# A change to a kernel

A Trainium2 kernel in raw Bass for eight cores. Each change is traced through the code before it is run; then its result is given, and at the end why.

## The inputs

From the reference program:

~~~python
kernel_name = 'mk_seq_preln_d1_jaxref_2048_480d27'
~~~

The reference program's inputs, by name, type and shape, before any split over the cores:

~~~text
L0_attn_u: float32 [1, 8192, 2048]
L0_attn_A_factors: float32 [8, 2, 2]
L0_attn_W_b_rank: float32 [2048, 64]
L0_attn_W_b_state: float32 [64, 256]
L0_attn_W_c_rank: float32 [256, 64]
L0_attn_W_c_model: float32 [64, 2048]
L0_attn_D_vec: float32 [2048]
L0_ffn_gate_w: int32 [8192, 2048]
L0_ffn_gate_scale: float32 [8192]
L0_ffn_up_w: int32 [8192, 2048]
L0_ffn_up_scale: float32 [8192]
L0_ffn_down_w: int32 [2048, 8192]
L0_ffn_down_scale: float32 [2048]
~~~

## The kernel

This version passes the check below. Parts that the changes do not touch are left out, as marked.

~~~python
import numpy as np
import concourse.bass as bass
import concourse.mybir as mybir
from concourse.bass_utils import run_bass_kernel_spmd
from contextlib import ExitStack
F32 = mybir.dt.float32
BF16 = mybir.dt.bfloat16
F16 = mybir.dt.float16
U8 = mybir.dt.uint8
AF = mybir.ActivationFunctionType
ALU = mybir.AluOpType
NCORE = 8
T = 1024
H = 512
KC = 16
D = 2048
NG = 4
NP = 8
UG = 3 * NP
NU = NG * UG
WB = NP * 128
NX = 8
NR = 3
NW = 3
EPS = 1e-5
LAG = 7
def build_nc():
    nc = bass.Bass("TRN2", target_bir_lowering=False)
    u_in = nc.dram_tensor("u_in", [D, T], F32, kind="ExternalInput")
    w_d = nc.dram_tensor("w_d", [NU, 128, 4 * WB], U8, kind="ExternalInput")
    wbr_d = nc.dram_tensor("wbr_d", [128, KC * 64], F32, kind="ExternalInput")
    wcmt_d = nc.dram_tensor("wcmt_d", [128, KC * 64], F32, kind="ExternalInput")
    wbs_d = nc.dram_tensor("wbs_d", [64, 256], F32, kind="ExternalInput")
    wcr_d = nc.dram_tensor("wcr_d", [128, 128], F32, kind="ExternalInput")
    wcm_d = nc.dram_tensor("wcm_d", [64, D], F32, kind="ExternalInput")
    dv_d = nc.dram_tensor("dv_d", [128, KC], F32, kind="ExternalInput")
    dvr_d = nc.dram_tensor("dvr_d", [1, D], F32, kind="ExternalInput")
    af_d = nc.dram_tensor("af_d", [1, 32], F32, kind="ExternalInput")
    gsc_d = nc.dram_tensor("gsc_d", [128, 64], F32, kind="ExternalInput")
    usc_d = nc.dram_tensor("usc_d", [128, 64], F32, kind="ExternalInput")
    dsc_d = nc.dram_tensor("dsc_d", [128, KC], F32, kind="ExternalInput")
    out_d = nc.dram_tensor("out_d", [D, T], F32, kind="ExternalOutput")
    ctx = ExitStack()
    sb = lambda name, shape, dt: ctx.enter_context(nc.sbuf_tensor(name, shape, dt))
    sem = lambda name: ctx.enter_context(nc.semaphore(name))
    with nc.sbuf_tensor("xln", [128, KC * T], BF16) as xln:
# ... lines 47 to 49 left out
    sbe = lambda name, shape, dt: early.enter_context(nc.sbuf_tensor(name, shape, dt))
    with nc.sbuf_tensor("xu", [128, 3 * T], F16) as xu:
# ... lines 52 to 57 left out
    xt = sb("xt", [128, 3 * NP * H], F16)
# ... lines 59 to 69 left out
    with nc.sbuf_tensor("x_sb", [128, KC * T], F32) as x_sb:
        pass
    hb = sb("hb", [128, 7 * NP * H], BF16)
    sg_sb = sb("sg_sb", [128, 4 * H], F32)
    early = ExitStack()
    with nc.sbuf_tensor("wt_sb", [128, 8 * 64], BF16) as wt_sb:
# ... lines 76 to 92 left out
    ts_sb = (ts0, ts1)
    raw_sb = [sb(f"raw{i}", [128, 4 * WB], U8) for i in range(NR)]
    gs_sb = sb("gs_sb", [128, 64], F32)
# ... lines 96 to 103 left out
    dvq = sb("dvq", [128, KC], F32)
    dsum = sb("dsum", [128, 2], F32)
    ndm = sb("ndm", [128, 2], F32)
    st6 = sb("st6", [128, 8 * 35], F32)
    sm = sb("sm", [128, 12 * 8], F32)
    rcol = sb("rcol", [128, 3 * 8], BF16)
    t3x = sb("t3x", [128, T], BF16)
    t3w = sb("t3w", [65, D], BF16)
    zx = sb("zx", [65, T], BF16)
    r1b = sb("r1b", [128, T], BF16)
    xs = sb("xs", [128, T], F32)
    eps_sb = sb("eps_sb", [128, 1], F32)
    n128 = sb("n128", [128, 1], F32)
    bank = [ctx.enter_context(nc.psum_tensor(f"bank{i}", [128, T], F32)) for i in range(4)]
    PA, PQ, PX, PS = bank
    Y = (PX, PS)
    PB = ((bank[0][:, 0:H], bank[0][:, H:T], bank[1][:, 0:H], bank[1][:, H:T]),
# ... lines 121 to 200 left out
    xt_done = sem("xt_done")
    conv0 = [sem("conv0_0"), sem("conv0_1")]
    conv = sem("conv")
    s_done = sem("s_done")
    std_half = sem("std_half")
    std_gate = sem("std_gate")
    std_up = sem("std_up")
    std_silu = sem("std_silu")
    p1_mm = sem("p1_mm")
    p6_mm = sem("p6_mm")
    p7_mm = sem("p7_mm")
    p5_mm = sem("p5_mm")
    p2_mm = sem("p2_mm")
    p4_mm = sem("p4_mm")
    p3_mm = sem("p3_mm")
    p1_cp = sem("p1_cp")
    u2_done = sem("u2_done")
    u3_done = sem("u3_done")
    c22_done = sem("c22_done")
    c21_done = sem("c21_done")
    c12_done = sem("c12_done")
    c11_rd = sem("c11_rd")
    silu_done = sem("silu_done")
    h_done = sem("h_done")
    t_done = sem("t_done")
# ... lines 226 to 233 left out
    def xk(k, lo=0, hi=T):
        return x_sb[:, k * T + lo:k * T + hi]
    def tile8(a):
        return a.rearrange("p (t c) -> p t c", t=8)
    def sm8(i):
        return sm[:, i * 8:(i + 1) * 8]
    def res_chunk(n):
        gr, what, j = unit(n)
        ci = NP * gr + j - 1
        return ci if what == 0 and 0 <= ci < KC else None
    def xlnk(k, lo=0, hi=T):
        return xln[:, k * T + lo:k * T + hi]
    def xhk(k):
        return xh[:, k * T:(k + 1) * T]
    def half(hh):
        return hh * H, (hh + 1) * H
    def unit(n):
        gr, i = divmod(n + 2, UG)
        if i < 2 * NP:
            return gr, i % 2, i // 2
        return gr, 2, i - 2 * NP
    def c11_count(n):
        gr, what, j = unit(n)
        return 2 * NP * gr + (NP if what == 2 else 0) + j
    def pair_tiles(gr, j):
        return 2 * NP * gr + j, 2 * NP * gr + NP + j
    A11, A12, A22, S3, S1, S2, S4 = range(7)
    def wblk(n, b):
        return w_sb[(n + 2) % NW][:, b * WB:(b + 1) * WB]
    def wk(n, b, k):
        return w_sb[(n + 2) % NW][:, b * WB + k * 128:b * WB + (k + 1) * 128]
    B11, T3, B21, B22, T1, T2, T4 = range(7)
    def hk(b, j):
        return hb[:, (b * NP + j) * H:(b * NP + j + 1) * H]
    def xk16(b, k):
        if b < T1:
            o = ((b // 2) * NP + k) * T + (b % 2) * H
            return xh[:, o:o + H]
        o = ((b - T1) * NP + k) * H
        return xt[:, o:o + H]
    def xall(b):
        if b < T1:
            v = xh[:, (b // 2) * NP * T:(b // 2 + 1) * NP * T]
            v = v.rearrange("p (k s) -> p k s", s=T)
            return v[:, :, (b % 2) * H:(b % 2 + 1) * H]
        v = xt[:, (b - T1) * NP * H:(b - T1 + 1) * NP * H]
        return v.rearrange("p (k s) -> p k s", s=H)
    C11, U2, P1, U3 = range(4)
    def ts(n, i):
        return ts_sb[n % 2][:, i * H:(i + 1) * H]
    def sg(i):
        return sg_sb[:, i * H:(i + 1) * H]
    with nc.Block() as blk:
        @blk.sync
        def _(y):
            y.dma_start(wbr_f[:, :], wbr_d[:, :]).then_inc(wbr_in, 16)
            per = KC // NX
            for q in range(NX):
                y.dma_start(x_v[:, per * q:per * (q + 1), :],
                            u_v[:, per * q:per * (q + 1), :]).then_inc(x_in[q], 16)
                if q == 0:
                    y.dma_start(wcm_f[:, :], wcmt_d[:, :]).then_inc(wcm_in, 16)
            for u in range(NR):
                y.dma_start(raw_sb[u][:, :], w_d[u, :, :]).then_inc(raw_in[u], 16)
            for c in range(KC):
                y.wait_ge(x_in[c * NX // KC], 16)
                y.dma_start(out_v[:, c, :], xk(c)).then_inc(x1_st, 16)
            y.dma_start(xs[:, :], u_v[:, 0, :]).then_inc(xs_in, 16)
            for u in range(NR, NU):
                if u < NR + 2:
                    y.wait_ge(conv0[u - NR], 4)
                else:
                    y.wait_ge(conv, 2 * (u - NR - 1))
                y.dma_start(raw_sb[u % NR][:, :], w_d[u, :, :]).then_inc(raw_in[u % NR], 16)
                ci = res_chunk(u - 6)
                if ci is not None and ci > 0:
                    y.wait_ge(res_st, 16 * ci)
                    y.dma_start(xs[:, :], u_v[:, ci, :]).then_inc(xs_in, 16)
            y.wait_ge(out_st[1], 32 * 4 * (NG - 1))
            y.wait_ge(h_done, 4 * NP * NG)
            for i in range(2):
                y.dma_start(sg_sb[:, 2 * i * H:2 * (i + 1) * H],
                            out_v[:, (i + 1) * NP - 1, :]).then_inc(last_in[i], 16)
            n = NU - 3
            y.wait_ge(c22_done, n + 1)
            y.dma_start(out_v[:, KC - 1, H:T], sg(3)).then_inc(last_st, 16)
            y.wait_ge(c11_rd, c11_count(n))
            y.dma_start(out_v[:, NP - 1, 0:H], sg(0)).then_inc(last_st, 16)
            y.wait_ge(c21_done, n + 1)
            y.dma_start(out_v[:, KC - 1, 0:H], sg(2)).then_inc(last_st, 16)
            y.wait_ge(c12_done, n + 1)
            y.dma_start(out_v[:, NP - 1, H:T], sg(1)).then_inc(last_st, 16)
            y.wait_ge(last_st, 64)
        @blk.gpsimd
        def _(g):
# ... lines 329 to 331 left out
            g.memset(rows[:, :], 0.0).then_inc(zero_set, 1)
            g.dma_start(gs_sb[:, :], gsc_d[:, :]).then_inc(scl_in, 16)
            g.dma_start(us_sb[:, :], usc_d[:, :]).then_inc(scl_in, 16)
            g.dma_start(ds_sb[:, :], dsc_d[:, :]).then_inc(scl_in, 16)
# ... lines 336 to 342 left out
            def butterfly(lvl):
                a, b = 1 << lvl, 128 >> lvl
                def v4(q):
                    return q[:, :].rearrange("p (a i b) -> p a i b", a=a, i=2, b=b)
                def fac(i):
                    col = lvl * 4 + 2 * i
                    f = af_sb[:, col:col + 2].unsqueeze(1).unsqueeze(3)
                    return f.to_broadcast([64, a, 2, b])
                src, dst, tmp = v4(qs[lvl % 2]), v4(qs[(lvl + 1) % 2]), v4(q2_sb)
                if lvl > 0:
                    g.wait_ge(bfly, 3 * lvl)
                g.tensor_mul(dst, src[:, :, 0:1, :].to_broadcast([64, a, 2, b]), fac(0)).then_inc(bfly, 1)
                g.tensor_mul(tmp, src[:, :, 1:2, :].to_broadcast([64, a, 2, b]), fac(1)).then_inc(bfly, 1)
                g.wait_ge(bfly, 3 * lvl + 2)
                g.tensor_add(dst, dst, tmp).then_inc(bfly, 1)
# ... lines 358 to 362 left out
            g.wait_ge(qt_mm, 1)
            g.memset(wt_sb[:, :], 0.0).then_inc(wt_zero, 1)
            g.wait_ge(raw_in[0], 16)
            for b in range(4):
                g.tensor_scalar_add(wblk(-2, b), raw_sb[0][:, b * WB:(b + 1) * WB],
                                    -128.0).then_inc(conv0[0], 1)
            g.wait_ge(x1_st, 16 * KC)
            for n in range(NU - 3):
                gr, what, c = unit(n)
                ci = res_chunk(n)
                if ci is not None:
                    if c == 0:
                        for i in range(2):
                            g.wait_ge(out_st[i], 32 * 4 * gr)
                    g.wait_ge(res_done, 2 * (ci + 1))
                    g.dma_start(out_v[:, ci, :], xs[:, :], accum_op=ALU.add).then_inc(res_st, 16)
                if what == 2:
                    if c == 0:
# ... lines 381 to 389 left out
            for i in range(2):
                g.wait_ge(out_st[i], 32 * (NG * NP // 2 - i))
        @blk.tensor
        def _(t):
            t.wait_ge(ones_set, 1)
            t.wait_ge(wbr_sum, 1)
            t.matmul(PS[:, 0:64], onesf[:, :], wsum[:, :], start=True, stop=True).then_inc(wbr_mm, 1)
            def wcm_mean():
                t.wait_ge(wcm_sum, 1)
                t.matmul(PS[:, H:H + 64], onesf[:, :], wsum[:, :],
                         start=True, stop=True).then_inc(wcm_mm, 1)
            def wdv_mean():
                t.wait_ge(dsum_done, 2)
                t.matmul(PS[:, 64:66], onesf[:, :], dsum[:, :],
                         start=True, stop=True).then_inc(dsum_mm, 1)
                t.wait_ge(wdv_sum, 1)
                t.matmul(PS[:, H + 64:H + 128], onesf[:, :], wsum[:, :],
                         start=True, stop=True).then_inc(wdv_mm, 1)
            def t3c_tiles(half_of):
                t.wait_ge(idents_cp, 2)
                t.wait_ge(wq1_done, 1)
                t.wait_ge(ndm_done, 1)
                t.wait_ge(wdv_cent, 1)
                if half_of > 0:
                    t.wait_ge(t3c_cp, half_of)
                for i in range(8):
                    k = 8 * half_of + i
                    mm = t.matmul(PS[0:64, i * 128:(i + 1) * 128], wb[:, k * 128 + 64:(k + 1) * 128],
                                  identb[:, :], start=True, stop=True)
                mm.then_inc(t3c_mm, 1)
            def gram():
                t.wait_ge(t3c_cp, 2)
                for k in range(KC):
                    w = wb[:, k * 128 + 64:(k + 1) * 128]
                    mm = t.matmul(PS[0:64, 0:64], w, w, start=(k == 0), stop=(k == KC - 1))
                mm.then_inc(m_mm, 1)
            def state_t():
                t.wait_ge(ident_set, 1)
                t.wait_ge(bfly, 24)
                t.matmul(PS[:, H:H + 64], q0_sb[:, 0:128], ident[0:64, 0:64],
                         start=True, stop=True)
                t.matmul(PS[:, H + 64:H + 128], q0_sb[:, 128:256], ident[0:64, 0:64],
                         start=True, stop=True).then_inc(qt_mm, 1)
            def state_g():
                t.wait_ge(att_in, 16)
                t.wait_ge(qt_cp, 1)
                t.matmul(PS[0:64, H:H + 64], qt_sb[:, 0:64], wcr_sb[:, 0:64],
                         start=True, stop=False)
                t.matmul(PS[0:64, H:H + 64], qt_sb[:, 64:128], wcr_sb[:, 64:128],
                         start=False, stop=True).then_inc(gw_mm, 1)
            def pass_b(k):
                for hh in range(2):
                    lo, hi = half(hh)
                    mm = t.matmul(PQ[:, lo:hi], wb[:, k * 128:(k + 1) * 128], xlnk(k, lo, hi),
                                  start=(k == 0), stop=(k == KC - 1))
                mm.then_inc(b_mm, 1)
# ... lines 446 to 485 left out
            for hh in range(2):
                lo, hi = half(hh)
                t.wait_ge(p1s_cp[hh], 1)
                t.matmul(PS[:, lo:hi], g_sb[:, :], p1_sb[:, lo:hi],
                         start=True, stop=True).then_inc(g_mm, 1)
            for k in range(KC - 5, KC):
                pass_b(k)
            for hh in range(2):
                lo, hi = half(hh)
                t.wait_ge(g2_cp[hh], 1)
                t.matmul(PQ[0:64, lo:hi], m_sb[:, :], g2_sb[0:64, lo:hi], start=False, stop=True,
                         skip_group_check=True).then_inc(mg_mm, 1)
            t.wait_ge(rowa_cp, 1)
            t.wait_ge(rowc_cp, 1)
# ... lines 500 to 508 left out
            def spread(ps, of, mm_sem):
                for i in range(8):
                    mm = t.matmul(ps[:, i * 128:(i + 1) * 128], of(i), identb[:, :],
                                  start=True, stop=True)
                    if i == 3:
                        mm.then_inc(mm_sem, 1)
                mm.then_inc(mm_sem, 1)
            def idle_work(n):
                for i in range(n):
                    t.matmul(PA[:, 0:H], identb[:, :], xlnk(i, 0, H), start=True, stop=True)
# ... lines 519 to 543 left out
            def std(k, u):
                for i in range(4):
                    lo, hi = half(i % 2)
                    b = (A11, A12, S3, A22)[2 * (i // 2) + k // NP]
                    mm = t.matmul(PB[u][i], wk(u - 2, b, k % NP), xh[:, k * T + lo:k * T + hi],
                                  start=(k == 0), stop=(k == KC - 1))
                    if k == KC - 1:
                        mm.then_inc((std_gate, std_up)[u], 1)
                return mm
# ... lines 553 to 566 left out
            for n in range(NU - 2):
                gr, what, j = unit(n)
                BA, BB, BC, BD = PB[n % 2]
                mv = hk if what == 2 else xk16
                fresh = what == 2 and j == 0
                t.wait_ge(conv, 2 * (n + 1))
                if n >= 2:
                    pgr, pwhat, pj = unit(n - 2)
                    if pwhat == 1:
                        t.wait_ge(h_done, 4 * (NP * pgr + pj) + 2)
                    else:
                        t.wait_ge(c11_rd, c11_count(n - 2))
                elif n == 0:
                    t.wait_ge(std_silu, 4)
                else:
                    t.wait_ge(h_done, 4)
                if fresh:
                    t.wait_ge(h_done, 4 * (NP * (gr + 1) - 1))
                for k in range(NP):
                    if fresh and k == NP - 1:
                        t.wait_ge(h_done, 4 * (NP * (gr + 1) - 1) + 2)
                    mm = t.matmul(BA, wk(n, A11, k), mv(B11, k), start=(k == 0), stop=(k == NP - 1))
                mm.then_inc(p1_mm, 1)
                t.wait_ge(s_done, 4 * n + 3)
                if n >= 2:
                    t.wait_ge(u2_done, n - 1)
                elif n == 0:
                    t.wait_ge(xt_done, 2)
                for d in (1, 2):
                    if n >= d and res_chunk(n - d) is not None:
                        t.wait_ge(res_rd, 2 * res_chunk(n - d) + d)
                if fresh:
                    t.wait_ge(t_done, 4 * (NP * (gr + 1) - 1))
                for k in range(NP):
                    if fresh and k == NP - 1:
                        t.wait_ge(t_done, 4 * (NP * (gr + 1) - 1) + 3)
                    mm = t.matmul(BB, wk(n, S2, k), mv(T2, k), start=(k == 0), stop=(k == NP - 1))
                mm.then_inc(p6_mm, 1)
                if n >= 2:
                    t.wait_ge(c21_done, n - 1)
                elif n == 0:
                    t.wait_ge(xt_done, 3)
                for k in range(NP):
                    mm = t.matmul(BD, wk(n, S3, k), mv(T3, k), start=(k == 0), stop=(k == NP - 1))
                mm.then_inc(p7_mm, 1)
                if n >= 2:
                    t.wait_ge(c12_done, n - 1)
                for k in range(NP):
                    mm = t.matmul(BC, wk(n, S1, k), mv(T1, k), start=(k == 0), stop=(k == NP - 1))
                mm.then_inc(p5_mm, 1)
                t.wait_ge(p1_cp, n + 1)
                for k in range(NP):
                    mm = t.matmul(BA, wk(n, A12, k), mv(B21, k), start=False, stop=(k == NP - 1),
                                  skip_group_check=True)
                mm.then_inc(p2_mm, 1)
                ci = res_chunk(n)
                if ci is not None:
                    if n == 0:
                        t.wait_ge(t3w_in, 32)
                        t.wait_ge(zx_cp, 2)
                        t.wait_ge(h_done, 4)
                    t.wait_ge(u2_done, n + 1)
                    for hh in range(2):
                        lo, hi = half(hh)
                        t.matmul(PB[(n + 1 + hh) % 2][1], t3w[:, ci * 128:(ci + 1) * 128],
                                 zx[:, lo:hi], start=True, stop=True).then_inc(res_mm, 1)
                t.wait_ge(u3_done, n + 1)
                if fresh:
                    t.wait_ge(t_done, 4 * NP * (gr + 1))
                elif n == 0:
                    t.wait_ge(xt_done, 4)
                for k in range(NP):
                    mm = t.matmul(BD, wk(n, A22, k), mv(T4, k), start=False, stop=(k == NP - 1),
                                  skip_group_check=True)
                mm.then_inc(p4_mm, 1)
                t.wait_ge(c22_done, n + 1)
                t.wait_ge(s_done, 4 * n + 4)
                for k in range(NP):
                    mm = t.matmul(BC, wk(n, S4, k), mv(B22, k), start=False, stop=(k == NP - 1),
                                  skip_group_check=True)
                mm.then_inc(p3_mm, 1)
        @blk.scalar
        def _(s):
            s.dma_start(dv_sb[:, :], dv_d[:, :]).then_inc(dv_in, 16)
            s.dma_start(af_sb[:, :], af_d[0:1, :].to_broadcast([64, 32])).then_inc(af_in, 16)
            s.dma_start(q0_sb[:, :], wbs_d[:, :]).then_inc(af_in, 16)
            s.dma_start(wcr_sb[:, :], wcr_d[:, :]).then_inc(att_in, 16)
            s.wait_ge(ones_set, 3)
            for k in range(KC):
# ... lines 656 to 660 left out
                if k in (9, 11):
                    i = (k - 9) // 2
                    s.wait_ge(t3c_mm, i + 1)
                    s.copy(t3c[0:64, i * T:(i + 1) * T], PS[0:64, :]).then_inc(t3c_cp, 1)
            def convert0(b):
                s.wait_ge(raw_in[1], 16)
                s.activation(wblk(-1, b), raw_sb[1][:, b * WB:(b + 1) * WB], AF.Identity,
                             bias=n128[:, :]).then_inc(conv0[1], 1)
            def rstd(i, var_sem):
                s.wait_ge(var_sem, 1)
                s.activation(sm8(8 + i), sm8(3 if i == 0 else 7), AF.Ln,
                             bias=eps_sb[:, :]).then_inc(ln_done, 1)
                s.wait_ge(ln_done, i + 1)
                s.activation(sm8(10 + i), sm8(8 + i), AF.Exp, scale=-0.5).then_inc(r_done, 1)
            s.wait_ge(a_mm, KC)
            s.copy(p1_sb[:, 0:H], PA[0:64, 0:H]).then_inc(p1s_cp[0], 1)
            s.wait_ge(p1s_cp[1], 1)
            s.copy(rows[0:3, :], PA[64:67, :]).then_inc(rowa_cp, 1)
            s.wait_ge(g_mm, 1)
            s.copy(g2_sb[:, 0:H], PS[:, 0:H]).then_inc(g2_cp[0], 1)
            rstd(0, var1)
            for hh in range(2):
                lo, hi = half(hh)
                s.wait_ge(r1_mm, hh + 1)
                s.copy(r1b[:, lo:hi], PQ[:, lo:hi]).then_inc(r1_cp, 1)
            rstd(1, var2)
            s.wait_ge(r2_mm, 1)
            s.copy(r2b[:, 0:H], PX[:, 0:H]).then_inc(r2_cp, 1)
            s.wait_ge(sx_mm, 2)
            s.copy(t3x[64:128, :], PS[64:128, :]).then_inc(t3x_done, 1)
            for k in range(KC):
                s.wait_ge(y_mm, k + 1)
                s.copy(xhk(k), Y[k % 2][:, :]).then_inc(xln_done, 1)
                if k == 1:
                    s.copy(zx[0:64, :], g2_sb[0:64, :]).then_inc(zx_cp, 1)
                if k == 4:
                    s.activation(zx[64:65, :], rows[0:1, :], AF.Identity, scale=-1.0).then_inc(zx_cp, 1)
                if k % 4 == 3:
                    convert0(k // 4)
            s.wait_ge(scl_in, 48)
            s.wait_ge(x1_st, 16 * KC)
            def convert(n, b):
                if b == 0:
                    s.wait_ge(raw_in[(n + 2) % NR], 16 * ((n + 2) // NR + 1))
                    if n >= NW:
                        s.wait_ge(p3_mm, n - NW + 1)
                    elif n == 1:
                        s.wait_ge(std_gate, 4)
                    elif n == 2:
                        s.wait_ge(std_up, 4)
                s.activation(w_sb[(n + 2) % NW][:, b * WB:(b + 2) * WB],
                             raw_sb[(n + 2) % NR][:, b * WB:(b + 2) * WB], AF.Identity,
                             bias=n128[:, :]).then_inc(conv, 1)
            convert(0, 0)
            convert(0, 2)
            for i in range(4):
                m = pair_tiles(0, 0)[i // 2]
                s.wait_ge(std_gate, i + 1)
                s.activation(sg(i), PB[0][i], AF.Silu,
                             scale=gs_sb[:, m:m + 1]).then_inc(std_silu, 1)
            convert(1, 0)
            convert(1, 2)
            for n in range(NU - 2):
                gr, what, j = unit(n)
                BA = PB[n % 2][0]
                s.wait_ge(p1_mm, n + 1)
                if n >= 2:
                    s.wait_ge(c12_done, n - 1)
                    pgr, pwhat, pj = unit(n - 2)
                    if pwhat == 1:
                        s.wait_ge(h_done, 4 * (NP * pgr + pj + 1))
                    if pwhat == 2:
                        s.wait_ge(out_st[n % 2], 32 * (4 * pgr + pj // 2 + 1))
                s.copy(ts(n, P1), BA).then_inc(p1_cp, 1)
                if n + 2 < NU - 2:
                    convert(n + 2, 0)
                    convert(n + 2, 2)
                if what == 1 or n == NU - 3:
                    continue
                if what == 0:
                    m, m2 = pair_tiles(gr, j)
                    fn, sc1, sc2 = AF.Silu, gs_sb[:, m:m + 1], gs_sb[:, m2:m2 + 1]
                    o11, o12, o21, o22 = sg(0), sg(1), sg(2), sg(3)
                    made = silu_done
                    s.wait_ge(h_done, 4 * (NP * gr + j))
                else:
                    fn, sc1, sc2 = AF.Identity, ds_sb[:, j:j + 1], ds_sb[:, NP + j:NP + j + 1]
                    o11, o12, o21, o22 = ts(n, C11), ts(n, U2), ts(n, P1), ts(n, U3)
                    made = ds_done
                s.wait_ge(c22_done, n + 1)
                s.activation(o22, o22, fn, scale=sc2).then_inc(made, 1)
                s.wait_ge(p2_mm, n + 1)
                s.activation(o11, BA, fn, scale=sc1).then_inc(c11_rd, 1)
                s.wait_ge(c21_done, n + 1)
                s.activation(o21, o21, fn, scale=sc2).then_inc(made, 1)
                s.wait_ge(c12_done, n + 1)
                s.activation(o12, o12, fn, scale=sc1).then_inc(made, 1)
        @blk.vector
        def _(v):
            v.memset(onesf[:, :], 1.0).then_inc(ones_set, 1)
            v.memset(eps_sb[:, :], EPS)
# ... lines 762 to 775 left out
            def stack_sum(src, sem_of):
                v.tensor_reduce(wsum[:, :], src[:, :].rearrange("p (k r) -> p r k", r=64),
                                axis=mybir.AxisListType.X, op=ALU.add).then_inc(sem_of, 1)
            def centre(dst, src, lo, sem_of):
                v.scalar_tensor_tensor(dst, PS[:, lo:lo + 64].unsqueeze(1).to_broadcast([128, KC, 64]),
                                       -1.0 / D, src, ALU.mult, ALU.add).then_inc(sem_of, 1)
            def cast(k):
                v.wait_ge(x_in[k * NX // KC], 16)
                v.tensor_copy(xlnk(k), xk(k)).then_inc(x_cast, 1)
            v.wait_ge(dv_in, 16)
            v.tensor_mul(dvq[:, :], dv_sb[:, :], dv_sb[:, :])
            v.tensor_scalar_mul(wa_v[:, :, 65:66], dv_sb[:, :].unsqueeze(2), 1.0 / D).then_inc(dvc_done, 1)
            v.drain()
            v.tensor_scalar_mul(wa_v[:, :, 66:67], dvq[:, :].unsqueeze(2), 1.0 / D).then_inc(dvc_done, 1)
            v.wait_ge(wbr_in, 16)
            stack_sum(wbr_f, wbr_sum)
# ... lines 792 to 812 left out
            v.tensor_mul(wcm_v, wcm_v,
                         dv_sb[:, :].unsqueeze(2).to_broadcast([128, KC, 64])).then_inc(wdv_done, 1)
            cast(4)
            v.wait_ge(wdv_done, 1)
# ... lines 817 to 850 left out
            def after(i):
                v.wait_ge(stat, i)
# ... lines 853 to 900 left out
            def coef(k):
                v.tensor_scalar(cf[:, (k % 2) * T:(k % 2 + 1) * T], r1b[:, :], dv_sb[:, k:k + 1], 1.0,
                                ALU.mult, ALU.add).then_inc(cf_done, 1)
            def xuk(k):
                return xu[:, (k % 3) * T:(k % 3 + 1) * T]
# ... lines 906 to 936 left out
            def x_sum(o, a, op, b):
                v.tensor_tensor(xall(o), xall(a), xall(b), op).then_inc(xt_done, 1)
            def w_s1(n):
                v.wait_ge(conv, 2 * (n + 1))
                v.tensor_add(wblk(n, S1), wblk(n, S3), wblk(n, A22)).then_inc(s_done, 1)
            def w_s3(n):
                v.tensor_sub(wblk(n, S3), wblk(n, A11), wblk(n, S3)).then_inc(s_done, 1)
            def w_s2(n):
                v.wait_ge(s_done, 4 * n + 1)
                v.tensor_sub(wblk(n, S2), wblk(n, S1), wblk(n, A11)).then_inc(s_done, 1)
            def w_s4(n):
                v.wait_ge(s_done, 4 * n + 3)
                v.tensor_sub(wblk(n, S4), wblk(n, A12), wblk(n, S2)).then_inc(s_done, 1)
            def h_tile(o, j, src, m, i):
                v.scalar_tensor_tensor(hk(o, j), src, us_sb[:, m:m + 1], sg(i),
                                       ALU.mult, ALU.mult).then_inc(h_done, 1)
            def h_sums(gr, j):
                n0 = NP * gr + j
                v.wait_ge(h_done, 4 * (n0 + 1))
                v.tensor_sub(hk(T1, j), hk(T3, j), hk(B11, j)).then_inc(t_done, 1)
                v.tensor_sub(hk(T3, j), hk(B22, j), hk(T3, j)).then_inc(t_done, 1)
                v.wait_ge(t_done, 4 * n0 + 1)
                v.tensor_sub(hk(T2, j), hk(B22, j), hk(T1, j)).then_inc(t_done, 1)
                v.wait_ge(t_done, 4 * n0 + 3)
                v.tensor_sub(hk(T4, j), hk(B21, j), hk(T2, j)).then_inc(t_done, 1)
            v.wait_ge(xln_done, KC)
            x_sum(T1, T3, ALU.subtract, B11)
            v.wait_ge(xt_done, 1)
            x_sum(T2, B22, ALU.subtract, T1)
            w_s1(0)
# ... lines 967 to 969 left out
            x_sum(T3, B22, ALU.subtract, T3)
            v.wait_ge(xt_done, 2)
            x_sum(T4, B21, ALU.subtract, T2)
            w_s4(0)
            v.wait_ge(scl_in, 48)
            v.wait_ge(x1_st, 16 * KC)
            for i, o in ((3, B22), (0, B11), (2, B21), (1, T3)):
                v.wait_ge(std_up, i + 1)
                v.wait_ge(std_silu, i + 1)
                h_tile(o, 0, PB[1][i], pair_tiles(0, 0)[i // 2], i)
            h_sums(0, 0)
            def last_add(o, src, c, sem_of):
                v.scalar_tensor_tensor(sg(o), src, ds_sb[:, c:c + 1], sg(o),
                                       ALU.mult, ALU.add).then_inc(sem_of, 1)
            def last_unit(n):
                BA, BB, BC, BD = PB[n % 2]
                v.wait_ge(p6_mm, n + 1)
                v.wait_ge(p1_cp, n + 1)
                v.tensor_add(ts(n, U2), BB, ts(n, P1)).then_inc(u2_done, 1)
                v.wait_ge(last_in[0], 16)
                v.wait_ge(u2_done, n + 1)
                last_add(1, ts(n, U2), NP - 1, last_w)
                v.wait_ge(p7_mm, n + 1)
                v.tensor_add(ts(n, U3), BD, ts(n, U2)).then_inc(u3_done, 1)
                v.wait_ge(last_in[1], 16)
                last_add(2, ts(n, U2), KC - 1, last_w)
                v.wait_ge(u3_done, n + 1)
                last_add(3, ts(n, U3), KC - 1, last_w)
                v.wait_ge(p5_mm, n + 1)
                v.wait_ge(last_w, 3)
                last_add(3, BC, KC - 1, c22_done)
                v.wait_ge(p2_mm, n + 1)
                last_add(0, BA, NP - 1, c11_rd)
                v.wait_ge(p4_mm, n + 1)
                last_add(2, BD, KC - 1, c21_done)
                v.wait_ge(p3_mm, n + 1)
                last_add(1, BC, NP - 1, c12_done)
            for n in range(NU - 2):
                gr, what, j = unit(n)
                BA, BB, BC, BD = PB[n % 2]
                last = n == NU - 3
                if last:
                    last_unit(n)
                    continue
                m, m2 = pair_tiles(gr, j)
                o22, o21, o12 = ((sg(3), sg(2), sg(1)) if what == 0 else
                                 (ts(n, U3), ts(n, P1), ts(n, U2)))
                hb_n = NP * gr + j
                v.wait_ge(p6_mm, n + 1)
                v.wait_ge(p1_cp, n + 1)
                v.tensor_add(ts(n, U2), BB, ts(n, P1)).then_inc(u2_done, 1)
                if what != 1:
                    w_s1(n + 1)
                elif what == 1:
                    w_s3(n + 1)
                v.wait_ge(p7_mm, n + 1)
                v.wait_ge(u2_done, n + 1)
                v.tensor_add(ts(n, U3), BD, ts(n, U2)).then_inc(u3_done, 1)
                if what != 1:
                    w_s3(n + 1)
                elif what == 1:
                    w_s2(n + 1)
                v.wait_ge(p5_mm, n + 1)
                v.wait_ge(u3_done, n + 1)
                v.tensor_add(o22, BC, ts(n, U3)).then_inc(c22_done, 1)
                if what != 1:
                    w_s2(n + 1)
# ... lines 1037 to 1040 left out
                if what == 1:
                    if j == 0:
                        v.wait_ge(p3_mm, UG * gr - 2)
                    v.wait_ge(silu_done, 3 * (hb_n - 1) + 1)
                    v.wait_ge(c22_done, n + 1)
                    h_tile(B22, j, o22, m2, 3)
                    v.wait_ge(p2_mm, n + 1)
                    v.wait_ge(c11_rd, c11_count(n - 1))
                    h_tile(B11, j, BA, m, 0)
                    w_s4(n + 1)
                ci = res_chunk(n)
                if ci is not None:
                    v.wait_ge(xs_in, 16 * (ci + 1))
                    for hh in range(2):
                        lo, hi = half(hh)
                        v.wait_ge(res_mm, 2 * ci + hh + 1)
                        v.scalar_tensor_tensor(xs[:, lo:hi], xs[:, lo:hi], dv_sb[:, ci:ci + 1],
                                               PB[(n + 1 + hh) % 2][1],
                                               ALU.mult, ALU.add).then_inc(res_rd, 1)
                v.wait_ge(p4_mm, n + 1)
                v.tensor_add(o21, BD, ts(n, U2)).then_inc(c21_done, 1)
                if what == 1:
                    v.wait_ge(silu_done, 3 * (hb_n - 1) + 2)
                    v.wait_ge(c21_done, n + 1)
                    h_tile(B21, j, o21, m2, 2)
                v.wait_ge(p3_mm, n + 1)
                v.tensor_add(o12, BC, ts(n, U2)).then_inc(c12_done, 1)
                if ci is not None:
                    for hh in range(2):
                        lo, hi = half(hh)
                        v.wait_ge(res_rd, 2 * ci + hh + 1)
                        v.tensor_mul(xs[:, lo:hi], xs[:, lo:hi], r1b[:, lo:hi]).then_inc(res_done, 1)
                if what == 1:
                    v.wait_ge(silu_done, 3 * (hb_n - 1) + 3)
                    v.wait_ge(c12_done, n + 1)
                    h_tile(T3, j, o12, m, 1)
                    h_sums(gr, j)
    ctx.close()
    return nc
_NC_CACHE = None
def kernel(L0_attn_u, L0_attn_A_factors, L0_attn_W_b_rank, L0_attn_W_b_state,
           L0_attn_W_c_rank, L0_attn_W_c_model, L0_attn_D_vec,
           L0_ffn_gate_w, L0_ffn_gate_scale, L0_ffn_up_w, L0_ffn_up_scale,
# ... lines 1084 to 1090 left out
    def lobyte(a):
        return np.ascontiguousarray(
            a.view(np.uint8).reshape(a.shape + (4,))[..., 0])
    def blocks(a, rows, rows2, lo, mid, hi):
        def blk(r, lo, hi):
            return a[r * 128:(r + 1) * 128, lo:hi].reshape(128, NP, 128).transpose(2, 1, 0)
        four = [blk(rows, lo, mid), blk(rows, mid, hi), blk(rows2, mid, hi), blk(rows2, lo, mid)]
        return np.stack(four, axis=1).reshape(128, 4 * WB)
    gate, up, down = lobyte(gate), lobyte(up), lobyte(down)
    units = []
    for gr in range(NG):
# ... lines 1102 to 1105 left out
        lo = 2 * WB * gr
# ... lines 1107 to 1125 left out
    if _NC_CACHE is None:
        _NC_CACHE = build_nc()
# ... lines 1128 to 1144 left out
~~~

## The check

Each version is built for the chip and then run in the instruction-level simulator with its race detector on. The run must end, and the outputs must be finite and agree with the reference within bounds. A version can fail by a data race, a semaphore race, a deadlock, NaN or inf, wrong values, a read of memory that it has not written, or a refusal by the build. The simulator fills memory that was never written with NaN and refuses most reads of bytes that still belong to an earlier tile.

## Change 1, to the kernel above

~~~diff
--- before.py
+++ after.py
@@ -12,6 +12,7 @@
 NCORE = 8
 T = 1024
 H = 512
+Q = 256
 KC = 16
 D = 2048
 NG = 4
@@ -20,7 +21,7 @@
 NU = NG * UG
 WB = NP * 128
 NX = 8
-NR = 3
+NR = 2
 NW = 3
 EPS = 1e-5
 LAG = 7
@@ -107,7 +108,9 @@
     st6 = sb("st6", [128, 8 * 35], F32)
     sm = sb("sm", [128, 12 * 8], F32)
     rcol = sb("rcol", [128, 3 * 8], BF16)
-    t3x = sb("t3x", [128, T], BF16)
+    with nc.sbuf_tensor("t3x", [128, T], BF16) as t3x:
+        pass
+    xq = sb("xq", [128, 3 * 4 * Q], F16)
     t3w = sb("t3w", [65, D], BF16)
     zx = sb("zx", [65, T], BF16)
     r1b = sb("r1b", [128, T], BF16)
@@ -206,6 +209,16 @@
     std_gate = sem("std_gate")
     std_up = sem("std_up")
     std_silu = sem("std_silu")
+    xq_done = sem("xq_done")
+    wq_done = sem("wq_done")
+    q16_mm = sem("q16_mm")
+    q24_mm = sem("q24_mm")
+    q75_mm = sem("q75_mm")
+    q3_mm = sem("q3_mm")
+    q1_cp = sem("q1_cp")
+    u2q_done = sem("u2q_done")
+    q5_rd = sem("q5_rd")
+    q_done = sem("q_done")
     p1_mm = sem("p1_mm")
     p6_mm = sem("p6_mm")
     p7_mm = sem("p7_mm")
@@ -281,6 +294,41 @@
     C11, U2, P1, U3 = range(4)
     def ts(n, i):
         return ts_sb[n % 2][:, i * H:(i + 1) * H]
+    def quart(n):
+        gr, what, j = unit(n)
+        return NP * gr + j - 1 if what < 2 and n >= 0 else None
+    def wq(n, name, k):
+        if name in ("a11", "a12"):
+            return wk(n + 1, A22, k + (4 if name == "a12" else 0))
+        if name == "a22":
+            return wk(n, A22, 4 + k)
+        i = ("s1", "s2", "s3", "s4").index(name)
+        return wk(n, (S2, S1)[i // 2], 4 * (i % 2) + k)
+    def wq_all(n, name):
+        lo = {"a11": 0, "a12": H, "a21": 0, "a22": H}.get(name)
+        if lo is not None:
+            return wblk(n + 1 if name in ("a11", "a12") else n, A22)[:, lo:lo + H]
+        i = ("s1", "s2", "s3", "s4").index(name)
+        return wblk(n, (S2, S1)[i // 2])[:, (i % 2) * H:(i % 2 + 1) * H]
+    QB = {"b11": (0, 0), "t3": (0, Q), "b21": (4, 0), "b22": (4, Q)}
+    QT = {"t1": 0, "t2": 1, "t4": 2}
+    def xqk(name, k):
+        if name in QB:
+            k0, lo = QB[name]
+            o = ((T4 - T1) * NP + k0 + k) * H + lo
+            return xt[:, o:o + Q]
+        o = (QT[name] * 4 + k) * Q
+        return xq[:, o:o + Q]
+    def xq_all(name):
+        if name in QB:
+            k0, lo = QB[name]
+            return xall(T4)[:, k0:k0 + 4, lo:lo + Q]
+        o = QT[name] * 4 * Q
+        return xq[:, o:o + 4 * Q].rearrange("p (k s) -> p k s", s=Q)
+    def tsq(n, i, hh):
+        return ts_sb[n % 2][:, i * H + hh * Q:i * H + (hh + 1) * Q]
+    def sgq(i, hh):
+        return sg_sb[:, i * H + hh * Q:i * H + (hh + 1) * Q]
     def sg(i):
         return sg_sb[:, i * H:(i + 1) * H]
     with nc.Block() as blk:
@@ -305,7 +353,7 @@
                 else:
                     y.wait_ge(conv, 2 * (u - NR - 1))
                 y.dma_start(raw_sb[u % NR][:, :], w_d[u, :, :]).then_inc(raw_in[u % NR], 16)
-                ci = res_chunk(u - 6)
+                ci = res_chunk(u - 5)
                 if ci is not None and ci > 0:
                     y.wait_ge(res_st, 16 * ci)
                     y.dma_start(xs[:, :], u_v[:, ci, :]).then_inc(xs_in, 16)
@@ -366,9 +414,29 @@
             for b in range(4):
                 g.tensor_scalar_add(wblk(-2, b), raw_sb[0][:, b * WB:(b + 1) * WB],
                                     -128.0).then_inc(conv0[0], 1)
+            g.wait_ge(xt_done, 4)
+            g.tensor_sub(xq_all("t1"), xq_all("t3"), xq_all("b11")).then_inc(xq_done, 1)
+            g.wait_ge(xq_done, 1)
+            g.tensor_sub(xq_all("t3"), xq_all("b22"), xq_all("t3")).then_inc(xq_done, 1)
+            g.tensor_sub(xq_all("t2"), xq_all("b22"), xq_all("t1")).then_inc(xq_done, 1)
+            g.wait_ge(xq_done, 3)
+            g.tensor_sub(xq_all("t4"), xq_all("b21"), xq_all("t2")).then_inc(xq_done, 1)
+            def quarter_sums(n, p):
+                g.wait_ge(conv, 2 * (n + 2))
+                g.wait_ge(s_done, 4 * (n + 1))
+                g.wait_ge(p6_mm, n + 1)
+                g.tensor_add(wq_all(n, "s1"), wq_all(n, "a21"), wq_all(n, "a22")).then_inc(wq_done, 1)
+                g.wait_ge(wq_done, 4 * p + 1)
+                g.tensor_sub(wq_all(n, "s2"), wq_all(n, "s1"), wq_all(n, "a11")).then_inc(wq_done, 1)
+                g.wait_ge(p5_mm, n + 1)
+                g.tensor_sub(wq_all(n, "s3"), wq_all(n, "a11"), wq_all(n, "a21")).then_inc(wq_done, 1)
+                g.wait_ge(wq_done, 4 * p + 2)
+                g.tensor_sub(wq_all(n, "s4"), wq_all(n, "a12"), wq_all(n, "s2")).then_inc(wq_done, 1)
             g.wait_ge(x1_st, 16 * KC)
             for n in range(NU - 3):
                 gr, what, c = unit(n)
+                if what == 0:
+                    quarter_sums(n, quart(n))
                 ci = res_chunk(n)
                 if ci is not None:
                     if c == 0:
@@ -587,6 +655,17 @@
                         t.wait_ge(h_done, 4 * (NP * (gr + 1) - 1) + 2)
                     mm = t.matmul(BA, wk(n, A11, k), mv(B11, k), start=(k == 0), stop=(k == NP - 1))
                 mm.then_inc(p1_mm, 1)
+                pq = quart(n)
+                if what == 1:
+                    E = PB[(n - 1) % 2][3]
+                    t.wait_ge(u2q_done, pq + 1)
+                    for k in range(4):
+                        t.matmul(E[:, 0:Q], wq(n - 1, "a12", k), xqk("b21", k),
+                                 start=False, stop=(k == 3), skip_group_check=True)
+                    for k in range(4):
+                        mm = t.matmul(E[:, Q:H], wq(n - 1, "a22", k), xqk("t4", k),
+                                      start=(k == 0), stop=(k == 3))
+                    mm.then_inc(q24_mm, 1)
                 t.wait_ge(s_done, 4 * n + 3)
                 if n >= 2:
                     t.wait_ge(u2_done, n - 1)
@@ -614,8 +693,20 @@
                 for k in range(NP):
                     mm = t.matmul(BC, wk(n, S1, k), mv(T1, k), start=(k == 0), stop=(k == NP - 1))
                 mm.then_inc(p5_mm, 1)
+                if what == 1:
+                    t.wait_ge(u3_done, n + 1)
+                    t.wait_ge(wq_done, 4 * (pq + 1))
+                    for k in range(4):
+                        t.matmul(BD[:, 0:Q], wq(n - 1, "s3", k), xqk("t3", k),
+                                 start=(k == 0), stop=(k == 3))
+                    for k in range(4):
+                        mm = t.matmul(BD[:, Q:H], wq(n - 1, "s1", k), xqk("t1", k),
+                                      start=(k == 0), stop=(k == 3))
+                    mm.then_inc(q75_mm, 1)
                 t.wait_ge(p1_cp, n + 1)
                 for k in range(NP):
+                    if fresh and k == NP - 1:
+                        t.wait_ge(h_done, 4 * NP * (gr + 1))
                     mm = t.matmul(BA, wk(n, A12, k), mv(B21, k), start=False, stop=(k == NP - 1),
                                   skip_group_check=True)
                 mm.then_inc(p2_mm, 1)
@@ -630,21 +721,38 @@
                         lo, hi = half(hh)
                         t.matmul(PB[(n + 1 + hh) % 2][1], t3w[:, ci * 128:(ci + 1) * 128],
                                  zx[:, lo:hi], start=True, stop=True).then_inc(res_mm, 1)
-                t.wait_ge(u3_done, n + 1)
-                if fresh:
-                    t.wait_ge(t_done, 4 * NP * (gr + 1))
-                elif n == 0:
-                    t.wait_ge(xt_done, 4)
-                for k in range(NP):
-                    mm = t.matmul(BD, wk(n, A22, k), mv(T4, k), start=False, stop=(k == NP - 1),
-                                  skip_group_check=True)
-                mm.then_inc(p4_mm, 1)
+                if what == 0:
+                    t.wait_ge(u3_done, n + 1)
+                    t.wait_ge(wq_done, 4 * pq + 2)
+                    if n == 0:
+                        t.wait_ge(xq_done, 4)
+                    for k in range(4):
+                        t.matmul(BD[:, Q:H], wq(n, "s2", k), xqk("t2", k),
+                                 start=(k == 0), stop=(k == 3))
+                    for k in range(4):
+                        mm = t.matmul(BD[:, 0:Q], wq(n, "a11", k), xqk("b11", k),
+                                      start=(k == 0), stop=(k == 3))
+                    mm.then_inc(q16_mm, 1)
+                if what == 2:
+                    t.wait_ge(u3_done, n + 1)
+                    if fresh:
+                        t.wait_ge(t_done, 4 * NP * (gr + 1))
+                    for k in range(NP):
+                        mm = t.matmul(BD, wk(n, A22, k), mv(T4, k), start=False,
+                                      stop=(k == NP - 1), skip_group_check=True)
+                    mm.then_inc(p4_mm, 1)
                 t.wait_ge(c22_done, n + 1)
                 t.wait_ge(s_done, 4 * n + 4)
                 for k in range(NP):
                     mm = t.matmul(BC, wk(n, S4, k), mv(B22, k), start=False, stop=(k == NP - 1),
                                   skip_group_check=True)
                 mm.then_inc(p3_mm, 1)
+                if what == 1:
+                    t.wait_ge(q5_rd, pq + 1)
+                    for k in range(4):
+                        mm = t.matmul(BD[:, Q:H], wq(n - 1, "s4", k), xqk("b22", k),
+                                      start=False, stop=(k == 3), skip_group_check=True)
+                    mm.then_inc(q3_mm, 1)
         @blk.scalar
         def _(s):
             s.dma_start(dv_sb[:, :], dv_d[:, :]).then_inc(dv_in, 16)
@@ -708,6 +816,9 @@
                         s.wait_ge(std_gate, 4)
                     elif n == 2:
                         s.wait_ge(std_up, 4)
+                elif n >= NW and unit(n - NW)[1] == 0:
+                    s.wait_ge(q24_mm, quart(n - NW) + 1)
+                    s.wait_ge(wq_done, 4 * (quart(n - NW) + 1))
                 s.activation(w_sb[(n + 2) % NW][:, b * WB:(b + 2) * WB],
                              raw_sb[(n + 2) % NR][:, b * WB:(b + 2) * WB], AF.Identity,
                              bias=n128[:, :]).then_inc(conv, 1)
@@ -735,6 +846,10 @@
                 if n + 2 < NU - 2:
                     convert(n + 2, 0)
                     convert(n + 2, 2)
+                if what == 1:
+                    s.wait_ge(c21_done, n)
+                    m2 = pair_tiles(gr, j)[1]
+                    s.activation(sg(2), sg(2), AF.Silu, scale=gs_sb[:, m2:m2 + 1]).then_inc(silu_done, 1)
                 if what == 1 or n == NU - 3:
                     continue
                 if what == 0:
@@ -751,8 +866,12 @@
                 s.activation(o22, o22, fn, scale=sc2).then_inc(made, 1)
                 s.wait_ge(p2_mm, n + 1)
                 s.activation(o11, BA, fn, scale=sc1).then_inc(c11_rd, 1)
-                s.wait_ge(c21_done, n + 1)
-                s.activation(o21, o21, fn, scale=sc2).then_inc(made, 1)
+                if what == 0:
+                    s.wait_ge(q16_mm, quart(n) + 1)
+                    s.copy(tsq(n, C11, 1), PB[n % 2][3][:, 0:Q]).then_inc(q1_cp, 1)
+                else:
+                    s.wait_ge(c21_done, n + 1)
+                    s.activation(o21, o21, fn, scale=sc2).then_inc(made, 1)
                 s.wait_ge(c12_done, n + 1)
                 s.activation(o12, o12, fn, scale=sc1).then_inc(made, 1)
         @blk.vector
@@ -950,13 +1069,16 @@
             def h_tile(o, j, src, m, i):
                 v.scalar_tensor_tensor(hk(o, j), src, us_sb[:, m:m + 1], sg(i),
                                        ALU.mult, ALU.mult).then_inc(h_done, 1)
-            def h_sums(gr, j):
+            def h_sums3(gr, j):
                 n0 = NP * gr + j
-                v.wait_ge(h_done, 4 * (n0 + 1))
+                v.wait_ge(h_done, 4 * n0 + 3)
                 v.tensor_sub(hk(T1, j), hk(T3, j), hk(B11, j)).then_inc(t_done, 1)
                 v.tensor_sub(hk(T3, j), hk(B22, j), hk(T3, j)).then_inc(t_done, 1)
                 v.wait_ge(t_done, 4 * n0 + 1)
                 v.tensor_sub(hk(T2, j), hk(B22, j), hk(T1, j)).then_inc(t_done, 1)
+            def h_sum4(gr, j):
+                n0 = NP * gr + j
+                v.wait_ge(h_done, 4 * (n0 + 1))
                 v.wait_ge(t_done, 4 * n0 + 3)
                 v.tensor_sub(hk(T4, j), hk(B21, j), hk(T2, j)).then_inc(t_done, 1)
             v.wait_ge(xln_done, KC)
@@ -973,11 +1095,12 @@
             w_s4(0)
             v.wait_ge(scl_in, 48)
             v.wait_ge(x1_st, 16 * KC)
-            for i, o in ((3, B22), (0, B11), (2, B21), (1, T3)):
+            for i, o in ((3, B22), (0, B11), (1, T3), (2, B21)):
                 v.wait_ge(std_up, i + 1)
                 v.wait_ge(std_silu, i + 1)
                 h_tile(o, 0, PB[1][i], pair_tiles(0, 0)[i // 2], i)
-            h_sums(0, 0)
+            h_sums3(0, 0)
+            h_sum4(0, 0)
             def last_add(o, src, c, sem_of):
                 v.scalar_tensor_tensor(sg(o), src, ds_sb[:, c:c + 1], sg(o),
                                        ALU.mult, ALU.add).then_inc(sem_of, 1)
@@ -1000,7 +1123,7 @@
                 last_add(3, BC, KC - 1, c22_done)
                 v.wait_ge(p2_mm, n + 1)
                 last_add(0, BA, NP - 1, c11_rd)
-                v.wait_ge(p4_mm, n + 1)
+                v.wait_ge(p4_mm, NP * NG)
                 last_add(2, BD, KC - 1, c21_done)
                 v.wait_ge(p3_mm, n + 1)
                 last_add(1, BC, NP - 1, c12_done)
@@ -1012,9 +1135,10 @@
                     last_unit(n)
                     continue
                 m, m2 = pair_tiles(gr, j)
-                o22, o21, o12 = ((sg(3), sg(2), sg(1)) if what == 0 else
-                                 (ts(n, U3), ts(n, P1), ts(n, U2)))
+                o22, o21, o12 = ((sg(3), None, sg(1)) if what == 0 else
+                                 (ts(n, C11 if what == 1 else U3), ts(n, P1), ts(n, U2)))
                 hb_n = NP * gr + j
+                pq = quart(n)
                 v.wait_ge(p6_mm, n + 1)
                 v.wait_ge(p1_cp, n + 1)
                 v.tensor_add(ts(n, U2), BB, ts(n, P1)).then_inc(u2_done, 1)
@@ -1044,6 +1168,20 @@
                     v.wait_ge(silu_done, 3 * (hb_n - 1) + 1)
                     v.wait_ge(c22_done, n + 1)
                     h_tile(B22, j, o22, m2, 3)
+                    E = PB[(n - 1) % 2][3]
+                    y = ts(n - 1, U3)
+                    v.wait_ge(q24_mm, pq + 1)
+                    v.tensor_add(tsq(n, P1, 0), E[:, 0:Q], tsq(n, U3, 0)).then_inc(q_done, 1)
+                    v.tensor_add(tsq(n, U3, 1), tsq(n - 1, C11, 0), tsq(n, U3, 1)).then_inc(q_done, 1)
+                    v.wait_ge(q75_mm, pq + 1)
+                    v.tensor_add(tsq(n - 1, C11, 1), BD[:, 0:Q], tsq(n - 1, C11, 0)).then_inc(q_done, 1)
+                    v.wait_ge(q_done, 4 * pq + 3)
+                    v.tensor_add(y.rearrange("p (h s) -> p h s", h=2),
+                                 tsq(n - 1, C11, 1).unsqueeze(1).to_broadcast([128, 2, Q]),
+                                 y.rearrange("p (h s) -> p h s", h=2)).then_inc(q_done, 1)
+                    v.wait_ge(q_done, 4 * pq + 4)
+                    v.tensor_add(sgq(2, 1), BD[:, Q:H], tsq(n - 1, U3, 1)).then_inc(q5_rd, 1)
+                    v.tensor_add(sgq(2, 0), E[:, Q:H], tsq(n - 1, U3, 0)).then_inc(c21_done, 1)
                     v.wait_ge(p2_mm, n + 1)
                     v.wait_ge(c11_rd, c11_count(n - 1))
                     h_tile(B11, j, BA, m, 0)
@@ -1057,12 +1195,12 @@
                         v.scalar_tensor_tensor(xs[:, lo:hi], xs[:, lo:hi], dv_sb[:, ci:ci + 1],
                                                PB[(n + 1 + hh) % 2][1],
                                                ALU.mult, ALU.add).then_inc(res_rd, 1)
-                v.wait_ge(p4_mm, n + 1)
-                v.tensor_add(o21, BD, ts(n, U2)).then_inc(c21_done, 1)
-                if what == 1:
-                    v.wait_ge(silu_done, 3 * (hb_n - 1) + 2)
-                    v.wait_ge(c21_done, n + 1)
-                    h_tile(B21, j, o21, m2, 2)
+                if what == 0:
+                    v.wait_ge(q1_cp, pq + 1)
+                    v.tensor_add(tsq(n, C11, 0), BD[:, Q:H], tsq(n, C11, 1)).then_inc(u2q_done, 1)
+                if what == 2:
+                    v.wait_ge(p4_mm, NP * gr + j + 1)
+                    v.tensor_add(o21, BD, ts(n, U2)).then_inc(c21_done, 1)
                 v.wait_ge(p3_mm, n + 1)
                 v.tensor_add(o12, BC, ts(n, U2)).then_inc(c12_done, 1)
                 if ci is not None:
@@ -1071,10 +1209,16 @@
                         v.wait_ge(res_rd, 2 * ci + hh + 1)
                         v.tensor_mul(xs[:, lo:hi], xs[:, lo:hi], r1b[:, lo:hi]).then_inc(res_done, 1)
                 if what == 1:
-                    v.wait_ge(silu_done, 3 * (hb_n - 1) + 3)
+                    v.wait_ge(silu_done, 3 * (hb_n - 1) + 2)
                     v.wait_ge(c12_done, n + 1)
                     h_tile(T3, j, o12, m, 1)
-                    h_sums(gr, j)
+                    h_sums3(gr, j)
+                    v.wait_ge(q3_mm, pq + 1)
+                    v.tensor_add(tsq(n, P1, 1), BD[:, Q:H], tsq(n, U3, 1)).then_inc(c21_done, 1)
+                    v.wait_ge(silu_done, 3 * (hb_n - 1) + 3)
+                    v.wait_ge(c21_done, n + 1)
+                    h_tile(B21, j, o21, m2, 2)
+                    h_sum4(gr, j)
     ctx.close()
     return nc
 _NC_CACHE = None
~~~

### Trace

1. Hunks in order.
 - `Q = 256`; `NR` 3→2.
 - `t3x` is released at once, and `xq` [128, 3072] F16 takes its place.
 - Ten new semaphores; helpers `quart`, `wq`, `wq_all`, `xqk`, `xq_all`, `tsq`, `sgq`.
 - Sync: the `xs` prefetch goes from `u - 6` to `u - 5`.
 - GpSimd: four quarter sums of x, plus `quarter_sums` in slots S2/S1 of gate units.
 - Tensor: q24, q75, q16, q3 groups in bank BD; p4 only in down units; an added `h_done` wait before p2.
 - Scalar: a wait in `convert`, `q1_cp`, and SiLU of `sg(2)` moved to up units.
 - Vector: h order B22, B11, T3, B21; split h sums; quarter combination; `c21_done` and `p4_mm` recounted.

2. Space. One raw buffer fewer frees 4·WB = 4096 bytes per partition. `xq` takes 3·4·256·2 = 6144, and released `t3x` gives back 2048. The net is 0, and `t3w` and later tensors keep their offsets. Tensors between raw and `xq` slide into the old raw2 range, which the old code filled by DMA at the start, so no early tensor lay there.

3. Does `xq` overwrite live `t3x`? The first `xq` write follows `g.wait_ge(xt_done, 4)`. The first x_sum follows `xln_done >= KC`, and each of those copies follows `y_mm`. The printed write of `t3x` precedes the y loop. The matmuls reading `t3x` are left out; the residual uses `t3w` and `zx`, and nothing printed reads `t3x` later.

4. Raw ring with NR=2. u=2 and 3 wait for conv0[0] and conv0[1] to reach 4. u=4 waits conv 2, which is unit 0, the user of slot 0. In general u−2 is unit u−4, whose count is 2(u−3): the printed formula. Unit 0 waits raw_in[0] at 32, its second load. At u, the `xs` load for unit u−5 needs the residual of unit u−7; by then raw is issued through unit u−2, so no cycle forms.

5. Quarter numbering. Unit 0 is (0, gate, 1), quart 0; unit 1 is (0, up, 1), quart 0; group 1's j=0 is quart 7, after quart 6. The last is 30. Thus `4 * p` counts of `wq_done` run without gaps.

6. Weights. `s1`/`s2` go into S2 after `p6_mm` and after `s_done >= 4(n+1)`, so w_s4 has read S2. `s3`/`s4` go into S1 after `p5_mm`. The a11/a12 operands are A22 of unit n+1, covered by `conv >= 2(n+2)`. The in-chain reads wait 4p+1 and 4p+2.

7. Can convert overwrite A22 early? The new `elif` aligns with `if b == 0`, so it runs for b=2, exactly the A22/S3 copy. For convert(3, 2) it waits q24_mm 1 and wq_done 4. For the up slot, convert(4) waits p3_mm 2 from unit 1; tensor passed wq_done 4 and q24 before that p3. S1/S2 of slot 0 are rewritten by w_s1(3) in vector unit 2, after vector waited q3_mm 1 in unit 1. Lines 1037-1040 (rest of the w_s schedule) are left out.

8. PSUM flags. In gate unit 0 p7 is read before q16 through u3_done. q16 starts Q:H, then starts 0:Q, clearing the bank's bits. By the Trainium skill's PSUM page a start clears bits, not data, over the 2 KiB bank, so finished Q:H survives. q24 then adds a12·b21 onto 0:Q, whose bits are set, and only afterwards starts Q:H. In unit 1 q75 starts 0:Q then Q:H, so q3's `start=False` adds onto set bits in Q:H. Every unfinished sum is the last one started in its bank.

9. Bank conflicts. q1_cp (Scalar) precedes the Vector read of Q:H. q24 waits u2q_done, so both readers are finished. q3 waits q5_rd, and the earlier read of BD[:,0:Q] was closed by q_done 4pq+3. The next p7 into E waits `c21_done >= n-1`.

10. Recount `c21_done`. Gate adds 0, up adds 2, down 1. After units 0 and 1 it is 2; at the first add in unit 1 it is 1. Tensor unit 2 waits 1, precisely the final read of E by Vector; unit 3 waits 2, the last BD read of unit 1. Scalar in unit 1 waits c21 1 before SiLU of sg(2). A down unit with n−2 a gate also meets its count at the first add of n−1. The half sgq(2,1) carries q5_rd only, but the c21 add follows it on Vector, which the skill calls strict FIFO.

11. Algebra. With up as row 1 and gate as row 2: U2q = P1+P6; c11 = E[0:Q]+U3; c12 = (P5+P3)+U2q+U3; c22 = P5+U3q+y; c21 = P4+U3q+y. t4 is b21−t2, so P4 adds with plus. s2, s3 and s4 agree with that form. U3 of an up unit must outlive its c22: c22 now goes to ts C11, and `c22_done` is waited before U3 is changed. For the gate unit, c22 read U3 before the silu_done that vector waits.

12. Scratch reuse. ts C11/U3 of unit n−1 are next written in unit n+1. U3 waits p7_mm(n+1), which follows c21; q1_cp follows q16, itself behind u3_done. Output DMAs on those slots were waited through out_st before p1_cp.

13. h order. Per tile the h counts are B22, B11, T3, B21. p1's +2 still means B11. h_sums3 at +3 has T3 and h_sum4 at +4 has B21. The fresh p2 would have lost its B21 guarantee, but the new wait `4 * NP * (gr + 1)` before k=7 supplies it; earlier tiles are covered by the first fresh wait. silu counts are sg3, sg1, sg2, matching +1, +2, +3.

14. Deadlock, traced at units 0–1. Scalar: convert(2), sg3, sg0, q1_cp after q16. q16 needs wq 2, which needs p6(0) and conv(1). Vector: u2q, then c12. Tensor unit 1: p1, q24 (u2q ready), p6, p7, p5, q75. Scalar convert(3, 2) waits q24, after p1_cp(1) has been given. Vector emits c21 before needing SiLU of sg2. For the last unit 93, p4_mm waits 32 = NP·NG, one per down unit. No cycle appears.

15. x quarters. t1, t3, t2, t4 give xq_done 1 to 4; t3 in place waits for t1's read, and t4 waits 3, meaning t2. Tensor waits 4 before the first q16. The views stay inside xt's T4 part and xq.

16. Weighing. No fault was found. The riskiest new access is the b=2 convert over A22 still used by q24 and GpSimd; the waits on `q24_mm` and `wq_done` in the `elif` close it. Remaining doubt sits in unseen `t3x` readers and the hidden w_s lines. The forecast is a pass.

Verdict before the run: it passes the check (chance of passing: 80 in 100).

### Result

The version passed the check. It also gave the right result on a Trainium2 chip.

## Why change 1 passed

A near version failed with a data race:

~~~text
RaceCondition: Single-core race (core 0)
READ(hb) without proper synchronization with prior op WRITE(hb) which is DVE instruction #399, but this READ is only synchronized with DVE instructions through #397.
Prior Instruction I-10555 : DVE TensorScalarPtr out=[dt.bfloat16@hb_set+11776:[[28672, 128], [1, 512]]] in=[dt.float32@ts1_set+1024:[[2048, 128], [1, 512]], dt.float32@us_sb_set+15:[[64, 128], [1, 1]], dt.float32@sg_sb_set+1024:[[2048, 128], [1, 512]]] op0=AluOpType.mult reverse0=False op1=AluOpType.mult reverse1=False apply_transpose=False is_tensor_scalar_addr=False is_scalar_tensor_tensor=True is_tensor_tensor_scan=False negate_second_output=False  update:S[h_done]++1
[cut]
~~~

From that version to this one:

~~~diff
--- before.py
+++ after.py
@@ -706,4 +706,6 @@
                 t.wait_ge(p1_cp, n + 1)
                 for k in range(NP):
+                    if fresh and k == NP - 1:
+                        t.wait_ge(h_done, 4 * NP * (gr + 1))
                     mm = t.matmul(BA, wk(n, A12, k), mv(B21, k), start=False, stop=(k == NP - 1),
                                   skip_group_check=True)
@@ -726,8 +728,8 @@
                         t.wait_ge(xq_done, 4)
                     for k in range(4):
-                        t.matmul(BD[:, 0:Q], wq(n, "a11", k), xqk("b11", k),
+                        t.matmul(BD[:, Q:H], wq(n, "s2", k), xqk("t2", k),
                                  start=(k == 0), stop=(k == 3))
                     for k in range(4):
-                        mm = t.matmul(BD[:, Q:H], wq(n, "s2", k), xqk("t2", k),
+                        mm = t.matmul(BD[:, 0:Q], wq(n, "a11", k), xqk("b11", k),
                                       start=(k == 0), stop=(k == 3))
                     mm.then_inc(q16_mm, 1)
~~~

On this point the kernel holds because the reader that the moved `h_tile(B21, ...)` left uncovered received its own wait. The easiest place to break was `p2` of the first down unit of a group. It reads `hk(B21, 7)` at k=7. Before the change, `h_sums` waited `4 * (n0 + 1)` on `h_done`, so the `t_done` waits before `BB` implied that all four h tiles existed. Now `h_sums3` waits only `4 * n0 + 3`, and `h_tile(B21, ...)` comes after it and after the `q3_mm` add. A `t_done` count of +3 therefore no longer covers B21. The added `t.wait_ge(h_done, 4 * NP * (gr + 1))` before the k=7 matmul does.

The near version lacks that wait. Its message names the write: `hb_set+11776` is 23·512, so b=2 and j=7, with `us_sb_set+15` giving m2=15 and `ts1_set+1024` the P1 part. That is group 0's last B21 tile. The reader is synchronized through #397 while the write is #399, which fits T2's sub at #397 and the `q3_mm` add between them. The cut message does not print the reader; by the printed code it is `p2` of unit 14, the only read of that tile that comes before any wait covering #399. The deciding rule comes from the code and the message: a reader needs a wait reached only after that write. A chip run of the near version: not run.

The second hunk is a separate repair, of a fault that the message does not report. With `a11` issued first, the `start` of the `s2` group clears the written bits of `0:Q` too, so the `start=False` matmuls of q24 would overwrite P1 there instead of adding to it. The order that step 8 traces, `s2` first and `a11` last, keeps those bits set.

The trace in hindsight. The forecast was right. Step 13 decided it: "would have lost its B21 guarantee", supplied by the new `h_done` wait.

Step 7 says "S1/S2 of slot 0"; unit 0 and unit 3 both use (n + 2) % 3 = 2. Also, `w_s1(3)` writes only S1; S2 is rewritten by `w_s2(3)`, later in the same vector unit. The rewrite order it gives still holds. Step 4's "residual of unit u−7" fails at a group's j=0, where the previous chunk's gate unit is ten units back, u−15; the wait is then easier to meet.

Steps 3 and 7 rested on left-out lines: the readers of `t3x` and the rest of the w_s schedule. For this run the pass shows no fault in either.

To carry over. When a change reorders writers and splits a helper that signalled for all of them, list every reader that relied on the old signal and check that each still waits for a count reached only after its own tile is written.
